# A change to a kernel

A Trainium2 kernel in raw Bass. Each change is traced through the code before it is run; then its result is given, and at the end why.

## The inputs

From the reference program:

~~~python
kernel_name = 'mk_prb_d1_jaxref_r8_0bf9f9'
~~~

The reference program's inputs, by name, type and shape:

~~~text
L0_attn_hidden_states: float32 [2, 1024, 512]
L0_attn_W_in: float32 [2048, 512]
L0_attn_conv_w: float32 [1024, 4]
L0_attn_conv_b: float32 [1024]
L0_attn_Wx: float32 [64, 1024]
L0_attn_dt_ln_w: float32 [32]
L0_attn_b_ln_w: float32 [16]
L0_attn_c_ln_w: float32 [16]
L0_attn_Wdt: float32 [1024, 32]
L0_attn_dt_bias: float32 [1024]
L0_attn_A: float32 [1024, 16]
L0_attn_D_param: float32 [1024]
L0_attn_W_out: float32 [512, 1024]
L0_ffn_qweight_gu: uint32 [64, 2752]
L0_ffn_qzeros_gu: uint32 [4, 344]
L0_ffn_scales_gu: float32 [4, 2752]
L0_ffn_g_idx_gu: int32 [512]
L0_ffn_qweight_down: uint32 [172, 512]
L0_ffn_qzeros_down: uint32 [10, 64]
L0_ffn_scales_down: float32 [10, 512]
L0_ffn_g_idx_down: int32 [1376]
~~~

## The kernel

This version passes the check below. Parts that the changes do not touch are left out, as marked.

~~~python
from contextlib import ExitStack
import concourse.bass as bass
from concourse import mybir
ALU = mybir.AluOpType
ACT = mybir.ActivationFunctionType
F32 = mybir.dt.float32
F32R = mybir.dt.float32r
U32 = mybir.dt.uint32
I32 = mybir.dt.int32
P = 128
T = 512
HID = 512
KT = HID // P
D = 1024
NC = D // P
N = 16
R = 32
XP = R + 2 * N
TAPS = 4
HALO = TAPS - 1
F = 1376
NF = -(-F // P)
GROUP = 128
G_GU = HID // GROUP
G_D = F // GROUP
EPS_LN = 1e-5
EPS_RMS = 1e-6
PAIR = 2
SPC = N // PAIR
STEPS = NC * SPC
FIRST = 0
NA, NBR = 4, 3
NDA, NHB = 4, 4
NGATE = 4
NCV = 3
HEAD = 8
POOL_LAG = 3
SUM_LAG = 3
G_STEP = [-6, 0] + [9 + (26 * j) // 8 for j in range(NF - 2)]
UP_STEP = [s + 1 for s in G_STEP]
RES_STEP = [8, 8, 8, 8]
DOWN_STEP = [8, 11] + [s + 5 for s in G_STEP[2:]]
HIGH_STEP = [-3, 9] + [s + 2 for s in UP_STEP[2:]]
GATE_STEP = [-9, -7, -4, 4, 11, 20, 27, 37]
EARLY = -10
DTZ_STEP = [12 * q - 2 for q in range(1, NC // 2)]
LOAD_X_STEP = 9
LN_STEP = 30
XT_STEP = [39, 39, 40, 40]
U_STEP = [42 + (10 * c) // 7 for c in range(NC)]
WX_STEP = [s + 5 for s in U_STEP]
MS_STEP = 58
DTZ0_STEP = 60
WOUT_STEP = [SPC * (c + 1) + 5 for c in range(NC - 1)] + [5]
PREADD = [s % 4 != 3 for s in range(STEPS)]
def at(steps, s):
    return [n for n, x in enumerate(steps) if x == s]
def width(j):
    return min(P, F - j * P)
def block_items(s):
    return ([("g", j) for j in at(G_STEP, s)] + [("up", j) for j in at(UP_STEP, s)]
            + [("gate", c) for c in at(GATE_STEP, s)])
def items(s):
    order = block_items(s)
    for q in at(DTZ_STEP, s):
        order += [("dtz", 2 * q + 2), ("dtz", 2 * q + 3)]
    order += [("down", j) for j in at(DOWN_STEP, s)]
    order += [("xt", t) for t in at(XT_STEP, s)]
    order += [("u", c) for c in at(U_STEP, s)]
    if s == MS_STEP:
        order.append(("ms", 0))
    if s == DTZ0_STEP:
        order += [("dtz", 0), ("dtz", 1)]
    order += [("wout", c) for c in at(WOUT_STEP, s)]
    if s - STEPS >= EARLY:
        order += block_items(s - STEPS)
    return order
ITERATION = [*range(HEAD, STEPS), *range(HEAD)]
ALL_ITEMS = [x for s in ITERATION for x in items(s)]
AHEAD = {x for s in range(EARLY, HEAD) for x in block_items(s)} | {("wout", NC - 1)}
E_ORDER = [x for s in range(EARLY, STEPS) for x in block_items(s) if x[0] != "up"]
PSUM_ORDER = [x for x in ALL_ITEMS if x[0] not in ("down", "wout")]
RING_A = [x for x in ALL_ITEMS if x[0] in ("gate", "u", "wout")]
RING_B = [x for x in ALL_ITEMS if x[0] in ("g", "up", "down")]
PSUM_PRE = PSUM_ORDER.index(("xt", 0))
A_PRE, B_PRE = RING_A.index(("u", 0)), RING_B.index(("g", 0))
UNIT = {("u", c): c for c in range(NC)}
# ... lines 88 to 92 left out
UNITS = len(UNIT)
KIND = {n: kind for kind, n in UNIT.items()}
VEC_LINKS = 110
ACT_LINKS = 4
def build(nc, x, W_in, conv_w, conv_b, Wx, dt_ln_w, b_ln_w, c_ln_w, Wdt, dt_bias, A, D_param, W_out,
          qw_gu, qz_gu, sc_gu, idx_gu, qw_d, qz_d, sc_d, idx_d, consts, out):
    tokens = x.shape[0] * x.shape[1]
    BLOCKS = tokens // T
    PER_SEQ = x.shape[1] // T
# ... lines 102 to 106 left out
    with ctx:
        def sb(name, shape, dt=F32):
            return ctx.enter_context(nc.sbuf_tensor(name, shape, dt))
        def sem(name):
            return ctx.enter_context(nc.semaphore(name))
        units = nc.dram_tensor("weight_units", [UNITS, P, 2 * T], F32, kind="Internal").ap()
        bc_dram = nc.dram_tensor("bc_rows", [2 * N, T], F32, kind="Internal").ap()
        bc_all = sb("bc_all", [P, 2 * N * T])
        B_bc = bc_all[:, 0:N * T].rearrange("p (n t) -> p n t", n=N)
# ... lines 116 to 118 left out
        ssm = sb("ssm", [P, (NDA + NHB) * PAIR * T])
        dA = ssm[:, 0:NDA * PAIR * T].rearrange("p (b k t) -> p b k t", b=NDA, k=PAIR)
        hb = ssm[:, NDA * PAIR * T:].rearrange("p (b k t) -> p b k t", b=NHB, k=PAIR)
# ... lines 122 to 132 left out
        sp_l = sb("sp_l", [P, 2, T])
        delta = sb("delta", [P, 4, T])
# ... lines 135 to 141 left out
        ident = cst[:, 0:P]
# ... lines 143 to 151 left out
        dtb = sb("dtb", [P, NC])
        dpar = sb("dpar", [P, NC])
        lnw = sb("lnw", [P, 1])
        carry = sb("carry", [P, NC * N])
# ... lines 156 to 160 left out
        ps = ctx.enter_context(nc.psum_tensor("ps", [P, 8, T], F32))
        acc = ps[:, 0:4, :]
        PB = [ps[:, 4, :], ps[:, 5, :]]
        Y = ps[:, 6, :]
        M = ps[:, 7, :]
# ... lines 166 to 177 left out
        p_full = sem("p_full"); p_read = [sem("p_read0"), sem("p_read1")]
        exp_done = sem("exp_done"); dbu_done = sem("dbu_done"); scan_done = sem("scan_done")
        p_done = sem("p_done"); pair_added = sem("pair_added"); nsum_done = sem("nsum_done")
# ... lines 181 to 197 left out
        vec_link = sem("vec_link"); act_link = sem("act_link")
        def step_no(i, s):
            return STEPS * i + (STEPS + s + 1)
        def chunk_no(i, c):
            return NC * i + (NC + c + 1)
        def added_no(i, s):
            return sum(PREADD) * i + sum(PREADD[k] if k >= 0 else 0 for k in range(s + 1)) if s >= 0 else (
                sum(PREADD) * i - sum(PREADD[k] for k in range(STEPS + s + 1, STEPS)))
        def limit(base, m):
            return cst[:, base:base + 1] if m is FIRST else cst[:, bass.ds(m + base, 1)]
        def wait(eng, semaphore, count):
            if not (isinstance(count, int) and count <= 0):
                eng.wait_ge(semaphore, count)
        def iteration(i, kind):
            back = kind in AHEAD
            return (0, -1) if i is None else (i, -back)
        def psum_at(i, shift, kind):
            pos = PSUM_ORDER.index(kind)
            bank, size = pos % 2, len(PSUM_ORDER)
            per = len(range(bank, size, 2))
            prologue = len([k for k in range(PSUM_PRE, size) if k % 2 == bank])
            return (bank, size * i + (size * shift + size - PSUM_PRE + pos + 1),
                    per * i + (per * shift + prologue + pos // 2 + 1))
        def psum_use(i, kind):
            return psum_at(*iteration(i, kind), kind)
        def psum_free(eng, i, kind):
            bank, _, nth = psum_use(i, kind)
            wait(eng, p_read[bank], nth - 1)
        def fill(ring, pre, slots, i, shift, kind):
            pos = ring.index(kind)
            per = len(ring) // slots
            prologue = len([k for k in range(pre, len(ring)) if k % slots == pos % slots])
            return pos % slots, per * i + (per * shift + prologue + pos // slots + 1)
        def unit_slot(eng, i, kind):
            if kind in RING_A:
                slot, times = fill(RING_A, A_PRE, NA, *iteration(i, kind), kind)
                eng.wait_ge(a_full[slot], 16 * times)
                return ring_a, slot
            slot, times = fill(RING_B, B_PRE, NBR, *iteration(i, kind), kind)
            eng.wait_ge(b_full[slot], 16 * times)
            return ring_b, slot
        WORDS = 2 * F * KT
        win_tiles = [ssm[:, 0:NC * HID].rearrange("p (r h) -> p r h", r=NC), u]
        words = bc_all[:, 0:WORDS].bitcast(U32).rearrange("p (k f) -> p k f", k=KT)
        wout_nat = bc_all[:, WORDS:WORDS + HID // P * D].rearrange("p (f d) -> p f d", f=HID // P)
        dword_tiles = [u, wout_nat[:, 0:HID // P, 0:HID]]
        dwords = [dword_tiles[j // NC][:, j % NC, :].bitcast(U32) for j in range(NF)]
        didx = u_raw[:].rearrange("p b t -> p (b t)")[0:G_D, 0:F]
        sc_raw = ssm[0:G_GU, 0:2 * F]
        z_int = ssm[0:G_GU, 2 * F:4 * F].bitcast(U32)
        qz_raw = ssm[0:G_GU, 4 * F:4 * F + F // 4].bitcast(U32)
        gidx = ffn_e[0:G_GU, :]
        dsc_raw = ffn_u[0:G_D, :]
        dz_int = ffn_g[0:G_D, :].bitcast(U32)
        dqz_raw = gate[0:G_D, NGATE - 1, 0:HID // 8].bitcast(U32)
        wx_nat = delta[0:XP, 0:2, :].rearrange("p a t -> p (a t)")
        wdt_nat = du[:, 0, 0:NC * R].rearrange("p (c r) -> p c r", c=NC)
        LOW = 32
        xT_flat = xT[:].rearrange("p a k t -> p (a k t)")
        ra_flat = ring_a[:].rearrange("p s a t -> p (s a t)")
        rb_flat = ring_b[:].rearrange("p s a t -> p (s a t)")
        sc_parts, z_rows, pick = xT_flat[:, 0:2 * F], rb_flat[:, 0:2 * F], h_hl[:, 0, :]
        dsc_parts, dz_rows, dpick = y_hl[:, 0, :], h_hl[:, 1, :], ra_flat[:, 0:F]
        stage = [t.rearrange("p (a t) -> p a t", a=2) for t in
                 (xT_flat[:, 3 * 2 * T:4 * 2 * T], ra_flat[:, 2 * 2 * T:3 * 2 * T], ra_flat[:, 3 * 2 * T:4 * 2 * T],
                  delta[:, 2:4, :].bitcast(F32R).rearrange("p a t -> p (a t)"))]
        STAGES = len(stage)
        w_int, w_deq = [ud[:, 0, :], ud[:, 1, :]], [sp_l[:, 0, :], sp_l[:, 1, :]]
        ZEROED = 10
        lnx = [conv[:, 0, :], conv[:, 1, :], conv[:, 2, :], e_cg[:]]
        res_tile, out_tile = [conv[:, 2, :], e_cg[:]], [conv[:, 0, :], conv[:, 1, :]]
        DEQ = 3 * NC
        def unit_view(tile, n):
            kind, k = KIND[n]
            if kind in ("g", "up") and width(k) < P:
                return tile.rearrange("p a (k f) -> p a k f", k=KT)[:, :, :, 0:width(k)]
            if kind == "down":
                return tile[0:width(k)]
            return tile
        def unit_dram(n):
            return unit_view(units[n].rearrange("p (a t) -> p a t", a=2), n)
        def unit_used(sp, i, shift, kind):
            if kind[0] == "down":
                wait(sp, down_done, NF * i + (NF * shift + kind[1] + 1))
            elif kind == ("wout", NC - 1):
                wait(sp, wout_done, chunk_no(i, NC * shift + NC - 1))
            elif kind[0] == "wout":
                wait(sp, wout_done, chunk_no(i, NC * shift + kind[1]))
            else:
                wait(sp, p_full, psum_at(i, shift, kind)[1])
        def load_down_words(sp):
            full = F // P
            for r in range(8):
                for tile, lo, hi in ((dword_tiles[0], 0, NC), (dword_tiles[1], NC, full)):
                    sp.dma_start(tile[r:P:8, 0:hi - lo, :].bitcast(U32),
                                 qw_d[P // 8 * lo:P // 8 * hi, :].rearrange("(j w) f -> w j f", w=P // 8)
                                 ).then_inc(dwords_full, 16)
                sp.dma_start(dwords[full][r:F - full * P:8, :], qw_d[P // 8 * full:, :]).then_inc(dwords_full, 16)
        def out_project(pe, into_acc, i, c):
            _, slot = unit_slot(pe, i, ("wout", c % NC))
            pe.wait_ge(yl_ready, chunk_no(i, c))
            into_acc(ring_a, slot, P, y_hl, c == -1, wout_done)
        block = ctx.enter_context(nc.Block())
        @block.sync
        def _(sp):
            def load_x(m, block_no):
                for t in range(KT):
                    sp.dma_start(lnx[t], x_tok[block_no, t]).then_inc(ln_full, 16)
# ... lines 306 to 326 left out
            def load(i, shift, kind):
                ring, pre, slots, tile, full = ((RING_A, A_PRE, NA, ring_a, a_full) if kind in RING_A
                                                else (RING_B, B_PRE, NBR, ring_b, b_full))
                pos, n = ring.index(kind), UNIT[kind]
                before = pos - slots
                if shift and ring[before][0] == "wout" and before >= pre:
                    sp.wait_ge(full[pos % slots], 16 * fill(ring, pre, slots, 0, -1, ring[before])[1])
                elif not (shift and before < pre):
                    unit_used(sp, i, shift - (before < 0), ring[before])
                sp.dma_start(unit_view(tile[:, pos % slots].bitcast(F32), n), unit_dram(n)).then_inc(
                    full[pos % slots], 16)
            for kind in ALL_ITEMS[ALL_ITEMS.index(("u", 0)):]:
# ... lines 339 to 362 left out
        def _(pe):
            def parts3(psum, stat, mov, start, stop):
                for k, (a, b) in enumerate(((0, 0), (0, 1), (1, 0))):
                    last = nc.tensor.matmul(psum, stat(a), mov(b), start=start and k == 0, stop=stop and k == 2,
                                            skip_group_check=True)
                return last
# ... lines 369 to 414 left out
            def project(i, kind, bank, w):
                ring, slot = unit_slot(pe, i, kind)
                psum_free(pe, i, kind)
                for f in range(KT):
                    last = parts3(PB[bank][0:w, :], lambda a: ring[:, slot, a, f * P:f * P + w],
                                  lambda b: xT[:, b, f, :], f == 0, f == KT - 1)
                last.then_inc(p_full, 1)
            def into_acc(ring, slot, rows, hl, last_of_block, done):
                for t in range(KT):
                    last = parts3(acc[:, t, :], lambda a: hl[0:rows, a, t * P:(t + 1) * P],
                                  lambda b: ring[0:rows, slot, b, :], False, last_of_block)
                last.then_inc(done, 1)
            def transposes(i, t):
                kind = ("xt", t)
                bank, _, _ = psum_use(i, kind)
                psum_free(pe, i, kind)
                for f in range(KT):
                    last = nc.tensor.transpose(PB[bank][:, f * P:(f + 1) * P], lnx[t][:, f * P:(f + 1) * P], ident)
                last.then_inc(p_full, 1)
            def x_project(m, c):
                if c == 0:
                    wait(pe, xdn_ready, m)
                pe.wait_ge(u_ready, NC * m + (c + 1))
                last = nc.tensor.matmul(M[0:XP, :], WxT[:, c, :], u[:, c, :], start=(c == 0), stop=(c == NC - 1),
                                        skip_group_check=True)
                if c == NC - 1:
                    last.then_inc(wx_done, 1)
            def mean_squares(i, m):
                bank, _, _ = psum_use(i, ("ms", 0))
                psum_free(pe, i, ("ms", 0))
                pe.wait_ge(sq_ready, m + 1)
                nc.tensor.matmul(PB[bank], mean_m[0:XP, :], sp_l[0:XP, 0, :], start=True, stop=True,
                                 skip_group_check=True).then_inc(p_full, 1)
            def delta_rows(i, c, m):
                bank, _, _ = psum_use(i, ("dtz", c))
                psum_free(pe, i, ("dtz", c))
                if m is not None:
                    pe.wait_ge(xdn_ready, m + 1)
                nc.tensor.matmul(PB[bank], WdtT[:, c * P:(c + 1) * P], xdn[:], start=True, stop=True,
                                 skip_group_check=True).then_inc(p_full, 1)
            def state_sum(i, s):
                c, g = divmod(s, SPC)
                if PREADD[s]:
                    pe.wait_ge(pair_added, added_no(i, s))
                else:
                    pe.wait_ge(p_done, step_no(i, s))
                if g == 0:
                    pe.wait_ge(y_added, chunk_no(i, c - 1))
                pairs = 1 if PREADD[s] else PAIR
                for k in range(pairs):
                    last = nc.tensor.matmul(Y, ident, dA[:, s % NDA, k, :], start=(g == 0 and k == 0),
                                            stop=(g == SPC - 1 and k == pairs - 1), skip_group_check=True)
                last.then_inc(nsum_done, 1)
            def mlp(i, s):
                for kind in block_items(s):
                    bank, _, _ = psum_use(i, kind)
                    project(i, kind, bank, width(kind[1]) if kind[0] in ("g", "up") else P)
            def front(i, m, s):
                for t in at(XT_STEP, s):
                    if t == 0:
                        pe.wait_ge(ln_norm, m + 1)
                    transposes(i, t)
                for c in at(U_STEP, s):
                    if c == 0:
                        pe.wait_ge(xt_ready, KT * m + KT)
                    bank, _, _ = psum_use(i, ("u", c))
                    project(i, ("u", c), bank, P)
                for c in at(WX_STEP, s):
                    x_project(m, c)
                if s == MS_STEP:
                    mean_squares(i, m)
                if s == DTZ0_STEP:
                    delta_rows(i, 0, m)
                    delta_rows(i, 1, m)
            def step(i, s, first=False):
                if not first or s >= SUM_LAG:
                    state_sum(i, s - SUM_LAG)
                mlp(i, s)
                for q in at(DTZ_STEP, s):
                    delta_rows(i, 2 * q + 2, None)
                    delta_rows(i, 2 * q + 3, None)
                for t in at(RES_STEP, s):
                    if t == 0:
                        pe.wait_ge(out_evac, KT * i + KT)
                    pe.wait_ge(tok_full[t % 2], 16 * (2 * i + (t // 2 + 1)))
                    nc.tensor.matmul(acc[:, t, :], ident, res_tile[t % 2], start=True, stop=False,
                                     skip_group_check=True).then_inc(res_done, 1)
                for j in at(DOWN_STEP, s):
                    _, slot = unit_slot(pe, i, ("down", j))
                    pe.wait_ge(hl_ready, NF * i + (j + 1))
                    into_acc(ring_b, slot, width(j), h_hl, False, down_done)
                if s >= HEAD:
                    front(i, i + 1, s)
                for c in at(WOUT_STEP, s):
                    if c < NC - 1:
                        out_project(pe, into_acc, i, c)
                    elif not first:
                        out_project(pe, into_acc, i, -1)
                if s - STEPS >= EARLY:
                    mlp(i + 1, s - STEPS)
            for s in range(XT_STEP[0], STEPS):
                front(None, FIRST, s)
                if s - STEPS >= EARLY:
                    mlp(0, s - STEPS)
# ... lines 519 to 526 left out
        def _(act):
            links = [0, 0, 0]
            def link(ins, i):
                links[i is not None] += 1
                ins.then_inc(act_link, 1)
                n = links[i is not None]
                act.wait_ge(act_link, n if i is None else ACT_LINKS * i + (links[0] + n))
            act.dma_start(wx_nat, Wx).then_inc(wsmall_full, 16)
            act.dma_start(wdt_nat, Wdt.rearrange("(c p) r -> p c r", p=P)).then_inc(wsmall_full, 16)
# ... lines 536 to 550 left out
            def layer_norm(m):
                act.wait_ge(ln_stats, m + 1)
                for t in range(KT):
                    last = nc.scalar.activation(lnx[t], lnx[t], ACT.Identity, bias=nmr[:, t:t + 1],
                                                scale=rstd[:, t:t + 1])
                last.then_inc(ln_norm, 1)
# ... lines 557 to 574 left out
            def x_high(i, t):
                bank, full, _ = psum_use(i, ("xt", t))
                act.wait_ge(p_full, full)
                nc.scalar.copy(xT[:, 0, :, t * P:(t + 1) * P],
                               PB[bank].rearrange("p (k t) -> p k t", k=KT)).then_inc(xh_ready, 1)
            def u_evacuate(i, m, c):
                bank, full, _ = psum_use(i, ("u", c))
                act.wait_ge(p_full, full)
                if m is not FIRST or c >= NCV:
                    act.wait_ge(u_ready, NC * m + (c - NCV + 1))
                nc.scalar.copy(u_raw[:, c % NCV, HALO:], PB[bank])
                nc.scalar.activation(conv[:, c % NCV, :], PB[bank], ACT.Identity, bias=cb[:, c:c + 1],
                                     scale=cw[:, c, TAPS - 1:TAPS]).then_inc(p_read[bank], 1)
            def u_tanh(m, c):
                act.wait_ge(cv_ready, NC * m + (c + 1))
                if m is not FIRST or c >= 1:
                    act.wait_ge(u_ready, NC * m + c)
                nc.scalar.activation(e_cg[:], conv[:, c % NCV, :], ACT.Tanh).then_inc(ue_ready, 1)
            def squares(m):
                act.wait_ge(wx_done, m + 1)
                if m is not FIRST:
                    act.wait_ge(delta_ready, NC // 2 * m)
                nc.scalar.activation(sp_l[0:XP, 0, :], M[0:XP, :], ACT.Square).then_inc(sq_ready, 1)
            def root_mean(i, m):
                bank, full, _ = psum_use(i, ("ms", 0))
                act.wait_ge(p_full, full)
                nc.scalar.activation(sp_l[0:XP, 0, :], PB[bank][0:XP, :], ACT.Sqrt,
                                     bias=eps_rms[0:XP, :]).then_inc(p_read[bank], 1)
            def store_bc(m):
                act.wait_ge(xdn_ready, m + 1)
                act.dma_start(bc_dram, xdn[R:XP, :]).then_inc(bc_stored, 16)
            def softplus(i, q, pairs, chunks):
                if i is not None:
                    act.wait_ge(delta_ready, pairs)
                    act.wait_ge(du_ready, chunks)
                for c in (2 * q, 2 * q + 1):
                    bank, full, read = psum_use(i, ("dtz", c))
                    act.wait_ge(p_full, full)
                    nc.scalar.activation(delta[:, c % 4, :], PB[bank], ACT.Identity, bias=dtb[:, c:c + 1])
                    nc.scalar.activation(sp_l[:, c % 2, :], PB[bank], ACT.Abs,
                                         bias=dtb[:, c:c + 1]).then_inc(p_read[bank], 1)
                for c in (2 * q, 2 * q + 1):
                    bank, _, read = psum_use(i, ("dtz", c))
                    act.wait_ge(p_read[bank], read)
                link(nc.scalar.activation(sp_l[:], sp_l[:], ACT.Exp, scale=-1.0), i)
                nc.scalar.activation(sp_l[:], sp_l[:], ACT.Ln, bias=1.0).then_inc(sp_ready, 1)
            def skip(i, c):
                act.wait_ge(yl_ready, chunk_no(i, c - 2))
                act.wait_ge(u_ready, NC * i + (c + 1))
                nc.scalar.activation(ud[:, c % 2, :], u[:, c % NC, :], ACT.Copy,
                                     scale=dpar[:, c % NC:c % NC + 1]).then_inc(ud_ready, 1)
            def y_high(i, c):
                act.wait_ge(y_gated, chunk_no(i, c))
                act.wait_ge(wout_done, chunk_no(i, c - 1))
                nc.scalar.copy(y_hl[:, 0, :], ud[:, c % 2, :]).then_inc(yh_ready, 1)
            def broadcast(i, rows, tile, g, full):
                act.dma_start(tile[:, g * PAIR:(g + 1) * PAIR, :],
                              bc_dram[rows + g * PAIR:rows + (g + 1) * PAIR, :].partition_broadcast(P)
                              ).then_inc(full[g], 16)
            def rows(i, g):
                act.wait_ge(dbu_done, step_no(i, g - SPC))
                broadcast(i, 0, B_bc, g, bb_full)
                act.wait_ge(p_done, step_no(i, g - SPC))
                broadcast(i, N, C_bc, g, cb_full)
            def rows_leave(i, ts):
                for t in ts:
                    if t == 0:
                        act.wait_ge(u_ready, NC * i + NC)
                        act.wait_ge(wout_done, chunk_no(i, -1))
                    if t >= 2:
                        act.wait_ge(tok_out[t % 2], 32 * i)
                    nc.scalar.copy(out_tile[t % 2], acc[:, t, :]).then_inc(out_evac, 1)
                    act.wait_ge(out_evac, KT * i + (t + 1))
                    act.dma_start(out_tok[loop_block[0], t], out_tile[t % 2]).then_inc(tok_out[t % 2], 16)
            def tanh_buffer_free(i, kind):
                pos = E_ORDER.index(kind)
                before, n = E_ORDER[pos - 1]
                if before == "g":
                    wait(act, h_ready, NF * i + (n + 1 - NF * (pos == 0)))
                else:
                    act.wait_ge(gate_ready, chunk_no(i, n - NC * (pos == 0)))
            def mlp(i, s):
                for j in at(G_STEP, s - 1):
                    w = width(j)
                    bank, full, _ = psum_use(i, ("g", j))
                    act.wait_ge(p_full, full)
                    wait(act, hl_ready, NF * i + j)
                    tanh_buffer_free(i, ("g", j))
                    nc.scalar.activation(ffn_e[0:w, :], PB[bank][0:w, :], ACT.Tanh, scale=0.5)
                    nc.scalar.mul(ffn_g[0:w, :], PB[bank][0:w, :], 0.5).then_inc(p_read[bank], 1)
                for j in at(UP_STEP, s - 1):
                    w = width(j)
                    bank, full, _ = psum_use(i, ("up", j))
                    act.wait_ge(p_full, full)
                    nc.scalar.copy(ffn_u[0:w, :], PB[bank][0:w, :]).then_inc(p_read[bank], 1)
                for j in at(HIGH_STEP, s):
                    w = width(j)
                    act.wait_ge(h_ready, NF * i + (j + 1))
                    wait(act, down_done, NF * i + j)
                    nc.scalar.copy(h_hl[0:w, 0, :], ffn_u[0:w, :]).then_inc(hh_ready, 1)
                for c in at(GATE_STEP, s - 1):
                    bank, full, _ = psum_use(i, ("gate", c))
                    act.wait_ge(p_full, full)
                    tanh_buffer_free(i, ("gate", c))
                    act.wait_ge(y_gated, chunk_no(i, c - NGATE))
                    nc.scalar.activation(ffn_e[:], PB[bank], ACT.Tanh, scale=0.5)
                    nc.scalar.mul(gate[:, c % NGATE, :], PB[bank], 0.5).then_inc(p_read[bank], 1)
            def front(i, m, s):
                for t in at(XT_STEP, s - 1):
                    x_high(i, t)
                for c in at(U_STEP, s - 1):
                    u_evacuate(i, m, c)
                for c in at(U_STEP, s - 3):
                    u_tanh(m, c)
                if s == MS_STEP:
                    squares(m)
                    root_mean(i, m)
                if s == DTZ0_STEP:
                    store_bc(m)
                if s == DTZ0_STEP + 1:
                    softplus(i, 0, NC // 2 * m, NC * m - 2)
                if s == DTZ0_STEP + 2:
                    act.wait_ge(bc_stored, 16 * (m + 1))
                    rows(m, 0)
                    rows(m, 1)
            def step(i, s, first=False):
                c, g = divmod(s, SPC)
                if s + 2 < SPC:
                    rows(i, s + 2)
                if g == 0:
                    act.wait_ge(delta_ready, NC // 2 * i + (c // 2 + 1))
                act.wait_ge(nsum_done, step_no(i, s - NDA))
                for k in range(PAIR):
                    last = nc.scalar.activation(dA[:, s % NDA, k, :], delta[:, c % 4, :], ACT.Exp,
                                                scale=A_sb[:, c, g * PAIR + k:g * PAIR + k + 1])
                last.then_inc(exp_done, 1)
                if g == 6:
                    skip(i, c + 1)
                mlp(i, s)
                for q in at(DTZ_STEP, s - 1):
                    softplus(i, q + 1, NC // 2 * i + (q + 1), NC * i + max(2 * q, 1))
                if g == 4 and not (first and c == 0):
                    y_high(i, c - 1)
                if not first:
                    rows_leave(i, {6: (0, 1), 7: (2, 3)}.get(s, ()))
                if s == LN_STEP + 1:
                    layer_norm(i + 1)
                if s >= HEAD:
                    front(i, i + 1, s)
                if s - STEPS >= EARLY:
                    mlp(i + 1, s - STEPS)
            for k in range(STAGES):
                act.wait_ge(stored[k], 16 * len(range(k, UNITS, STAGES)))
            for s in range(XT_STEP[0], STEPS):
                front(None, FIRST, s)
                if s - STEPS >= EARLY:
                    mlp(0, s - STEPS)
            skip(0, 0)
            loop_block = [None]
            for s in range(HEAD):
                step(0, s, True)
# ... lines 736 to 747 left out
        def _(pool):
            for tile in (sc_parts, z_rows, pick, dsc_parts, dz_rows, dpick, WdtT[:], xdn[:], carry[:], halo[:]):
                nc.gpsimd.memset(tile.bitcast(F32), 0.0).then_inc(zeroed, 1)
            def rsqrt_var(m):
                pool.wait_ge(ln_var, m + 1)
                nc.gpsimd.tensor_tensor(rstd[:], rstd[:], minus_half.broadcast_to([P, KT]),
                                        ALU.pow).then_inc(ln_pow, 1)
            rsqrt_var(FIRST)
            for n in range(DEQ, UNITS):
                pool.wait_ge(prep_hi, n + 1)
                nc.gpsimd.tensor_tensor(unit_view(stage[n % STAGES][:, 1:2, :], n),
                                        unit_view(w_deq[n % 2].rearrange("p (a t) -> p a t", a=1), n),
                                        unit_view(stage[n % STAGES][:, 0:1, :], n).bitcast(F32),
                                        ALU.subtract).then_inc(prep_lo, 1)
            pool.sem_inc(dbu_done, STEPS)
            pool.sem_inc(yl_ready, NC)
            def y_low(i, c):
                pool.wait_ge(yh_ready, chunk_no(i, c))
                nc.gpsimd.tensor_tensor(y_hl[:, 1, :], ud[:, c % 2, :], y_hl[:, 0, :].bitcast(F32),
                                        ALU.subtract).then_inc(yl_ready, 1)
            def mlp(i, s):
                for j in at(HIGH_STEP, s):
                    w = width(j)
                    pool.wait_ge(hh_ready, NF * i + (j + 1))
                    nc.gpsimd.tensor_tensor(h_hl[0:w, 1, :], ffn_u[0:w, :], h_hl[0:w, 0, :].bitcast(F32),
                                            ALU.subtract).then_inc(hl_ready, 1)
            def pair_sum(i, s):
                if PREADD[s]:
                    pool.wait_ge(p_done, step_no(i, s))
                    nc.gpsimd.tensor_tensor(dA[:, s % NDA, 0, :], dA[:, s % NDA, 0, :], dA[:, s % NDA, 1, :],
                                            ALU.add).then_inc(pair_added, 1)
            def step(i, s, first=False):
                c, g = divmod(s, SPC)
                if g == 0:
                    pool.wait_ge(du_ready, NC * i + (c + 1))
                if c == 0:
                    pool.wait_ge(bb_full[g], 16 * (i + 1))
                pool.wait_ge(p_done, step_no(i, s - NHB))
                nc.gpsimd.tensor_tensor(hb[:, s % NHB, :, :], B_bc[:, g * PAIR:(g + 1) * PAIR, :],
                                        du[:, c % 2, :].unsqueeze(1).broadcast_to([P, PAIR, T]),
                                        ALU.mult).then_inc(dbu_done, 1)
                if not first or s >= POOL_LAG:
                    pair_sum(i, s - POOL_LAG)
                mlp(i, s)
                if g == 4 and not (first and c == 0):
                    y_low(i, c - 1)
                if s == LN_STEP:
                    rsqrt_var(i + 1)
                if s - STEPS >= EARLY:
                    mlp(i + 1, s - STEPS)
            for s in range(EARLY, 0):
                mlp(0, s)
            for s in range(HEAD):
                step(0, s, True)
            with pool.Fori(0, BLOCKS) as i:
                for s in range(HEAD, STEPS):
                    step(i, s)
# ... lines 805 to 807 left out
        def _(dve):
            links = [0, 0]
            def link(ins, i=None):
                links[i is not None] += 1
                ins.then_inc(vec_link, 1)
                n = links[i is not None]
                dve.wait_ge(vec_link, n if i is None else VEC_LINKS * i + (links[0] + n))
            def group_rows(idx, groups, tmp, pick_rows, n, parts):
                link(nc.vector.tensor_scalar(tmp, idx.bitcast(I32), 0.0, float(groups), ALU.is_lt, ALU.mult))
                link(nc.vector.tensor_tensor(tmp, tmp, idx.bitcast(I32), ALU.add))
                link(nc.vector.tensor_scalar(tmp, tmp, 0.0, float(groups - 1), ALU.max, ALU.min))
                for lo in range(parts):
                    link(nc.vector.tensor_scalar(pick_rows[LOW * lo:LOW * lo + groups, :], tmp,
                                                 row_col[0:groups, :], None, ALU.is_equal))
            def scale_rows(raw, zero_words, zeros, groups, parts, rows):
                zv = zeros.rearrange("g (w k) -> g w k", k=8)
                for k in range(8):
                    last = nc.vector.tensor_scalar(zv[:, :, k], zero_words, 4 * k, 15, ALU.logical_shift_right,
                                                   ALU.bitwise_and)
                link(last)
                nc.vector.tensor_scalar(rows[0:groups, :], zeros, 1.0, None, ALU.add)
                link(nc.vector.tensor_copy(parts[0:groups, :], raw))
                nc.vector.tensor_tensor(parts[LOW:LOW + groups, :], raw, parts[0:groups, :].bitcast(F32),
                                        ALU.subtract)
# ... lines 832 to 835 left out
            def low_part(n):
                dve.wait_ge(prep_hi, n + 1)
                nc.vector.tensor_tensor(stage[n % STAGES][:, 1, :], ps[:, n % 4, :],
                                        stage[n % STAGES][:, 0, :].bitcast(F32), ALU.subtract).then_inc(prep_lo, 1)
            def ln_statistics(i, m):
# ... lines 841 to 847 left out
                link(last, i)
                nc.vector.tensor_scalar(rstd[:], mv[:, :, 1], EPS_LN, None, ALU.add).then_inc(ln_var, 1)
                dve.wait_ge(ln_pow, m + 1)
                nc.vector.scalar_tensor_tensor(nmr[:], mv[:, :, 0], -1.0, rstd[:], ALU.mult,
# ... lines 852 to 864 left out
            for n in range(DEQ, UNITS):
# ... lines 866 to 870 left out
                if kind == "down":
# ... lines 872 to 875 left out
                    Z, S, W = ps[0:w, 4 + n % 4, :], ps[0:w, n % 4, :], w_deq[n % 2][0:w, :]
# ... lines 877 to 902 left out
            def x_low(i, t):
# ... lines 904 to 906 left out
                nc.vector.tensor_tensor(xT[:, 1, :, t * P:(t + 1) * P],
                                        PB[bank].rearrange("p (k t) -> p k t", k=KT),
                                        xT[:, 0, :, t * P:(t + 1) * P].bitcast(F32), ALU.subtract
                                        ).then_inc(p_read[bank], 1)
                if t == KT - 1:
                    for b in range(2):
                        _, _, read = psum_use(i, ("xt", KT - 2 + b))
                        dve.wait_ge(p_read[psum_use(i, ("xt", KT - 2 + b))[0]], read)
                    dve.sem_inc(xt_ready, KT)
            def taps(i, m, c):
                bank, _, read = psum_use(i, ("u", c))
                dve.wait_ge(p_read[bank], read)
                link(nc.vector.tensor_scalar(u_raw[:, c % NCV, 0:HALO], halo[:, c, :],
                                             limit(lim0, m), limit(lim0 + nlim, m),
# ... lines 921 to 928 left out
            def u_silu(i, m, c):
                dve.wait_ge(ue_ready, NC * m + (c + 1))
                if m is not FIRST:
                    dve.wait_ge(ud_ready, NC * m + (c + 1))
                nc.vector.scalar_tensor_tensor(u[:, c, :], e_cg[:], 1.0, conv[:, c % NCV, :], ALU.add,
                                               ALU.mult).then_inc(u_ready, 1)
            def norm_rows(i, m):
                bank, _, read = psum_use(i, ("ms", 0))
                dve.wait_ge(p_read[bank], read)
                if m is not FIRST:
                    dve.wait_ge(bc_stored, 16 * m)
                link(nc.vector.reciprocal(sp_l[0:XP, 0, :], sp_l[0:XP, 0, :]), i)
                nc.vector.scalar_tensor_tensor(xdn[0:XP, :], M[0:XP, :], lnw[0:XP, 0:1], sp_l[0:XP, 0, :],
                                               ALU.mult, ALU.mult).then_inc(xdn_ready, 1)
            def delta_pair(pairs, q=0):
                dve.wait_ge(sp_ready, pairs + 1)
                z = delta[:, q % 2 * 2:q % 2 * 2 + 2, :]
                nc.vector.scalar_tensor_tensor(z, z, 0.0, sp_l[:], ALU.max, ALU.add).then_inc(delta_ready, 1)
            def du_rows(c, chunks, pairs):
                if chunks is not FIRST:
                    dve.wait_ge(dbu_done, SPC * chunks + (STEPS - SPC))
                dve.wait_ge(delta_ready, pairs + 1)
                dve.wait_ge(u_ready, chunks + 1)
                nc.vector.tensor_tensor(du[:, c % 2, :], delta[:, c % 4, :], u[:, c, :],
                                        ALU.mult).then_inc(du_ready, 1)
            def keep_state(i, s):
                c, g = divmod(s % STEPS, SPC)
                dve.wait_ge(scan_done, step_no(i, s))
                n = c * N + g * PAIR
                return nc.vector.tensor_copy(carry[:, n:n + PAIR], hb[:, s % NHB, :, T - 1])
            def times_c(i, s):
                c, g = divmod(s, SPC)
                if c == 0:
                    dve.wait_ge(cb_full[g], 16 * (i + 1))
                nc.vector.tensor_tensor(dA[:, s % NDA, :, :], hb[:, s % NHB, :, :],
                                        C_bc[:, g * PAIR:(g + 1) * PAIR, :], ALU.mult).then_inc(p_done, 1)
            loop_block = [None]
            def mlp(i, s):
                for j in at(UP_STEP, s - 1):
                    w = width(j)
                    for kind in (("g", j), ("up", j)):
                        bank, _, read = psum_use(i, kind)
                        dve.wait_ge(p_read[bank], read)
                    link(nc.vector.scalar_tensor_tensor(ffn_g[0:w, :], ffn_e[0:w, :], 1.0, ffn_g[0:w, :],
                                                        ALU.add, ALU.mult), loop_block[0])
                    nc.vector.tensor_tensor(ffn_u[0:w, :], ffn_g[0:w, :], ffn_u[0:w, :],
                                            ALU.mult).then_inc(h_ready, 1)
                for c in at(GATE_STEP, s - 1):
                    bank, _, read = psum_use(i, ("gate", c))
                    dve.wait_ge(p_read[bank], read)
                    nc.vector.scalar_tensor_tensor(gate[:, c % NGATE, :], ffn_e[:], 1.0, gate[:, c % NGATE, :],
                                                   ALU.add, ALU.mult).then_inc(gate_ready, 1)
# ... lines 981 to 993 left out
            def gated_y(i, c):
                dve.wait_ge(nsum_done, step_no(i, SPC * (c + 1) - 1))
                dve.wait_ge(ud_ready, chunk_no(i, c))
                dve.wait_ge(gate_ready, chunk_no(i, c))
                nc.vector.tensor_tensor(ud[:, c % 2, :], Y, ud[:, c % 2, :], ALU.add).then_inc(y_added, 1)
                dve.wait_ge(y_added, chunk_no(i, c))
                nc.vector.tensor_tensor(ud[:, c % 2, :], ud[:, c % 2, :], gate[:, c % NGATE, :],
                                        ALU.mult).then_inc(y_gated, 1)
            def step(i, s, first=False):
                loop = None if first else loop_block[0]
                c, g = divmod(s, SPC)
                if g == 0:
                    states = carry[:, c * N:(c + 1) * N]
                    link(nc.vector.tensor_scalar(states, states, limit(lim0, i), limit(lim0 + nlim, i), ALU.min,
                                                 ALU.max), loop)
                if g == 3 and not (first and c == 0):
                    gated_y(i, c - 1)
                dve.wait_ge(exp_done, step_no(i, s))
                dve.wait_ge(dbu_done, step_no(i, s))
                before = not first or s >= 1
                for k in range(PAIR):
                    if k == 1 and before:
                        keep_state(i, s - 1).then_inc(vec_link, 1)
                        links[loop is not None] += 1
                        mark = links[loop is not None]
                    n = c * N + g * PAIR + k
                    last = nc.vector.tensor_tensor_scan(hb[:, s % NHB, k, :], dA[:, s % NDA, k, :],
                                                        hb[:, s % NHB, k, :], carry[:, n:n + 1],
                                                        ALU.mult, ALU.add)
                last.then_inc(scan_done, 1)
                if before:
                    dve.wait_ge(vec_link, mark if loop is None else VEC_LINKS * loop + (links[0] + mark))
                    times_c(i, s - 1)
                mlp(i, s)
                for q in at(DTZ_STEP, s - 2):
                    delta_pair(NC // 2 * i + (q + 1), q + 1)
                if g == 5 and c < NC - 1:
                    du_rows(c + 1, NC * i + (c + 1), NC // 2 * i + (c + 1) // 2)
                if s == LN_STEP:
                    ln_statistics(i, i + 1)
                if s >= HEAD:
                    front(i, i + 1, s)
                if s - STEPS >= EARLY:
                    mlp(i + 1, s - STEPS)
            for s in range(XT_STEP[0], STEPS):
                front(None, FIRST, s)
                if s - STEPS >= EARLY:
                    mlp(0, s - STEPS)
# ... lines 1042 to 1051 left out
_INS = ["L0_attn_hidden_states", "L0_attn_W_in", "L0_attn_conv_w", "L0_attn_conv_b", "L0_attn_Wx",
# ... lines 1053 to 1056 left out
def constants(batch, length):
    import numpy as np
    per = length // T
    blocks = batch * per
    mean = np.zeros((P, P), np.float32)
    for lo, hi in ((0, R), (R, R + N), (R + N, XP)):
        mean[lo:hi, lo:hi] = 1.0 / (hi - lo)
    limits = [0.0 if m % per == 0 else 3.0e38 for m in range(blocks + 1)]
    cols = [np.eye(P, dtype=np.float32), mean, np.arange(P, dtype=np.float32)[:, None],
            np.full((P, 1), -0.5, np.float32), np.full((P, 1), EPS_RMS, np.float32)]
    cols += [np.tile(np.array([v], np.float32), (P, 1)) for v in limits + [-v for v in limits]]
    return np.concatenate(cols, axis=1)
def kernel(**inputs):
# ... lines 1070 to 1074 left out
    for name in _INS:
        a = np.ascontiguousarray(inputs[name])
        arrays[name] = a
        args.append(nc.dram_tensor(name, a.shape, mybir.dt.from_np(a.dtype), kind="ExternalInput").ap())
    shape = arrays[_INS[0]].shape
    arrays["consts"] = constants(shape[0], shape[1])
    args.append(nc.dram_tensor("consts", arrays["consts"].shape, F32, kind="ExternalInput").ap())
    args.append(nc.dram_tensor("out", shape, F32, kind="ExternalOutput").ap())
# ... lines 1083 to 1086 left out
~~~

## The check

Each version is built for the chip and then run in the instruction-level simulator with its race detector on. The run must end, and the outputs must be finite and agree with the reference within bounds. A version can fail by a data race, a semaphore race, a deadlock, NaN or inf, wrong values, a read of memory that it has not written, or a refusal by the build. The simulator fills memory that was never written with NaN and refuses most reads of bytes that still belong to an earlier tile. The race detector takes semaphore waits and drains, with what follows from them, as order. Queue order serves between TensorE's matmuls and transposes, except in the row-tile case below; on another engine it does not order a compute instruction's write after an earlier compute instruction's read, whatever the distance. It also counts as data races, when nothing orders them, two engines on one PSUM bank and 32-partition quadrant, reads included; two matmuls from different row tiles of one tiling mode into one bank and quadrant; and two Pool instructions in which different Q7 cores both read or both write the same 16 partitions, the cores being counted from each operand's start partition. A wait on an engine's compute instruction covers its earlier compute instructions. Most reads of SBUF or PSUM bytes last written under another tensor's name are refused, padding included.

## Change 1, to the kernel above

~~~diff
--- before.py
+++ after.py
@@ -29,8 +29,8 @@
 SPC = N // PAIR
 STEPS = NC * SPC
 FIRST = 0
-NA, NBR = 4, 3
-NDA, NHB = 4, 4
+NA, NBR = 3, 3
+NDA, NHB = 6, 3
 NGATE = 4
 NCV = 3
 HEAD = 8
@@ -53,6 +53,10 @@
 DTZ0_STEP = 60
 WOUT_STEP = [SPC * (c + 1) + 5 for c in range(NC - 1)] + [5]
 PREADD = [s % 4 != 3 for s in range(STEPS)]
+DA_SLOT = [s % NDA for s in range(STEPS)]
+HB_SLOT = [s % NHB for s in range(STEPS - 1)] + [1]
+def since(slots, s):
+    return next(d for d in range(1, STEPS) if slots[s - d] == slots[s])
 def at(steps, s):
     return [n for n, x in enumerate(steps) if x == s]
 def width(j):
@@ -62,8 +66,8 @@
             + [("gate", c) for c in at(GATE_STEP, s)])
 def items(s):
     order = block_items(s)
-    for q in at(DTZ_STEP, s):
-        order += [("dtz", 2 * q + 2), ("dtz", 2 * q + 3)]
+    for k in (0, 1):
+        order += [("dtz", 2 * q + 2 + k) for q in at(DTZ_STEP, s - k)]
     order += [("down", j) for j in at(DOWN_STEP, s)]
     order += [("xt", t) for t in at(XT_STEP, s)]
     order += [("u", c) for c in at(U_STEP, s)]
@@ -259,7 +263,8 @@
         sc_parts, z_rows, pick = xT_flat[:, 0:2 * F], rb_flat[:, 0:2 * F], h_hl[:, 0, :]
         dsc_parts, dz_rows, dpick = y_hl[:, 0, :], h_hl[:, 1, :], ra_flat[:, 0:F]
         stage = [t.rearrange("p (a t) -> p a t", a=2) for t in
-                 (xT_flat[:, 3 * 2 * T:4 * 2 * T], ra_flat[:, 2 * 2 * T:3 * 2 * T], ra_flat[:, 3 * 2 * T:4 * 2 * T],
+                 (xT_flat[:, 3 * 2 * T:4 * 2 * T], ra_flat[:, 2 * 2 * T:3 * 2 * T],
+                  ssm[:, (NDA + NHB - 1) * 2 * T:].bitcast(F32R),
                   delta[:, 2:4, :].bitcast(F32R).rearrange("p a t -> p (a t)"))]
         STAGES = len(stage)
         w_int, w_deq = [ud[:, 0, :], ud[:, 1, :]], [sp_l[:, 0, :], sp_l[:, 1, :]]
@@ -462,7 +467,7 @@
                     pe.wait_ge(y_added, chunk_no(i, c - 1))
                 pairs = 1 if PREADD[s] else PAIR
                 for k in range(pairs):
-                    last = nc.tensor.matmul(Y, ident, dA[:, s % NDA, k, :], start=(g == 0 and k == 0),
+                    last = nc.tensor.matmul(Y, ident, dA[:, DA_SLOT[s], k, :], start=(g == 0 and k == 0),
                                             stop=(g == SPC - 1 and k == pairs - 1), skip_group_check=True)
                 last.then_inc(nsum_done, 1)
             def mlp(i, s):
@@ -490,9 +495,9 @@
                 if not first or s >= SUM_LAG:
                     state_sum(i, s - SUM_LAG)
                 mlp(i, s)
-                for q in at(DTZ_STEP, s):
-                    delta_rows(i, 2 * q + 2, None)
-                    delta_rows(i, 2 * q + 3, None)
+                for k in (0, 1):
+                    for q in at(DTZ_STEP, s - k):
+                        delta_rows(i, 2 * q + 2 + k, None)
                 for t in at(RES_STEP, s):
                     if t == 0:
                         pe.wait_ge(out_evac, KT * i + KT)
@@ -603,16 +608,16 @@
             def store_bc(m):
                 act.wait_ge(xdn_ready, m + 1)
                 act.dma_start(bc_dram, xdn[R:XP, :]).then_inc(bc_stored, 16)
-            def softplus(i, q, pairs, chunks):
+            def softplus_in(i, c, pairs, chunks):
                 if i is not None:
                     act.wait_ge(delta_ready, pairs)
                     act.wait_ge(du_ready, chunks)
-                for c in (2 * q, 2 * q + 1):
-                    bank, full, read = psum_use(i, ("dtz", c))
-                    act.wait_ge(p_full, full)
-                    nc.scalar.activation(delta[:, c % 4, :], PB[bank], ACT.Identity, bias=dtb[:, c:c + 1])
-                    nc.scalar.activation(sp_l[:, c % 2, :], PB[bank], ACT.Abs,
-                                         bias=dtb[:, c:c + 1]).then_inc(p_read[bank], 1)
+                bank, full, _ = psum_use(i, ("dtz", c))
+                act.wait_ge(p_full, full)
+                nc.scalar.activation(delta[:, c % 4, :], PB[bank], ACT.Identity, bias=dtb[:, c:c + 1])
+                nc.scalar.activation(sp_l[:, c % 2, :], PB[bank], ACT.Abs,
+                                     bias=dtb[:, c:c + 1]).then_inc(p_read[bank], 1)
+            def softplus(i, q):
                 for c in (2 * q, 2 * q + 1):
                     bank, _, read = psum_use(i, ("dtz", c))
                     act.wait_ge(p_read[bank], read)
@@ -692,7 +697,9 @@
                 if s == DTZ0_STEP:
                     store_bc(m)
                 if s == DTZ0_STEP + 1:
-                    softplus(i, 0, NC // 2 * m, NC * m - 2)
+                    softplus_in(i, 0, NC // 2 * m, NC * m - 2)
+                    softplus_in(i, 1, NC // 2 * m, NC * m - 2)
+                    softplus(i, 0)
                 if s == DTZ0_STEP + 2:
                     act.wait_ge(bc_stored, 16 * (m + 1))
                     rows(m, 0)
@@ -703,16 +710,19 @@
                     rows(i, s + 2)
                 if g == 0:
                     act.wait_ge(delta_ready, NC // 2 * i + (c // 2 + 1))
-                act.wait_ge(nsum_done, step_no(i, s - NDA))
+                act.wait_ge(nsum_done, step_no(i, s - since(DA_SLOT, s)))
                 for k in range(PAIR):
-                    last = nc.scalar.activation(dA[:, s % NDA, k, :], delta[:, c % 4, :], ACT.Exp,
+                    last = nc.scalar.activation(dA[:, DA_SLOT[s], k, :], delta[:, c % 4, :], ACT.Exp,
                                                 scale=A_sb[:, c, g * PAIR + k:g * PAIR + k + 1])
                 last.then_inc(exp_done, 1)
                 if g == 6:
                     skip(i, c + 1)
                 mlp(i, s)
-                for q in at(DTZ_STEP, s - 1):
-                    softplus(i, q + 1, NC // 2 * i + (q + 1), NC * i + max(2 * q, 1))
+                for k in (0, 1):
+                    for q in at(DTZ_STEP, s - 1 - k):
+                        softplus_in(i, 2 * q + 2 + k, NC // 2 * i + (q + 1), NC * i + max(2 * q, 1))
+                for q in at(DTZ_STEP, s - 3):
+                    softplus(i, q + 1)
                 if g == 4 and not (first and c == 0):
                     y_high(i, c - 1)
                 if not first:
@@ -774,7 +784,7 @@
             def pair_sum(i, s):
                 if PREADD[s]:
                     pool.wait_ge(p_done, step_no(i, s))
-                    nc.gpsimd.tensor_tensor(dA[:, s % NDA, 0, :], dA[:, s % NDA, 0, :], dA[:, s % NDA, 1, :],
+                    nc.gpsimd.tensor_tensor(dA[:, DA_SLOT[s], 0, :], dA[:, DA_SLOT[s], 0, :], dA[:, DA_SLOT[s], 1, :],
                                             ALU.add).then_inc(pair_added, 1)
             def step(i, s, first=False):
                 c, g = divmod(s, SPC)
@@ -782,8 +792,8 @@
                     pool.wait_ge(du_ready, NC * i + (c + 1))
                 if c == 0:
                     pool.wait_ge(bb_full[g], 16 * (i + 1))
-                pool.wait_ge(p_done, step_no(i, s - NHB))
-                nc.gpsimd.tensor_tensor(hb[:, s % NHB, :, :], B_bc[:, g * PAIR:(g + 1) * PAIR, :],
+                pool.wait_ge(p_done, step_no(i, s - since(HB_SLOT, s)))
+                nc.gpsimd.tensor_tensor(hb[:, HB_SLOT[s], :, :], B_bc[:, g * PAIR:(g + 1) * PAIR, :],
                                         du[:, c % 2, :].unsqueeze(1).broadcast_to([P, PAIR, T]),
                                         ALU.mult).then_inc(dbu_done, 1)
                 if not first or s >= POOL_LAG:
@@ -955,12 +965,12 @@
                 c, g = divmod(s % STEPS, SPC)
                 dve.wait_ge(scan_done, step_no(i, s))
                 n = c * N + g * PAIR
-                return nc.vector.tensor_copy(carry[:, n:n + PAIR], hb[:, s % NHB, :, T - 1])
+                return nc.vector.tensor_copy(carry[:, n:n + PAIR], hb[:, HB_SLOT[s], :, T - 1])
             def times_c(i, s):
                 c, g = divmod(s, SPC)
                 if c == 0:
                     dve.wait_ge(cb_full[g], 16 * (i + 1))
-                nc.vector.tensor_tensor(dA[:, s % NDA, :, :], hb[:, s % NHB, :, :],
+                nc.vector.tensor_tensor(dA[:, DA_SLOT[s], :, :], hb[:, HB_SLOT[s], :, :],
                                         C_bc[:, g * PAIR:(g + 1) * PAIR, :], ALU.mult).then_inc(p_done, 1)
             loop_block = [None]
             def mlp(i, s):
@@ -1017,15 +1027,15 @@
                         links[loop is not None] += 1
                         mark = links[loop is not None]
                     n = c * N + g * PAIR + k
-                    last = nc.vector.tensor_tensor_scan(hb[:, s % NHB, k, :], dA[:, s % NDA, k, :],
-                                                        hb[:, s % NHB, k, :], carry[:, n:n + 1],
+                    last = nc.vector.tensor_tensor_scan(hb[:, HB_SLOT[s], k, :], dA[:, DA_SLOT[s], k, :],
+                                                        hb[:, HB_SLOT[s], k, :], carry[:, n:n + 1],
                                                         ALU.mult, ALU.add)
                 last.then_inc(scan_done, 1)
                 if before:
                     dve.wait_ge(vec_link, mark if loop is None else VEC_LINKS * loop + (links[0] + mark))
                     times_c(i, s - 1)
                 mlp(i, s)
-                for q in at(DTZ_STEP, s - 2):
+                for q in at(DTZ_STEP, s - 4):
                     delta_pair(NC // 2 * i + (q + 1), q + 1)
                 if g == 5 and c < NC - 1:
                     du_rows(c + 1, NC * i + (c + 1), NC // 2 * i + (c + 1) // 2)
~~~

### Trace

1. Hunks in order.
 - Constants: `NA` 4→3, `NDA` 4→6, `NHB` 4→3. This resizes `ring_a` use, `dA`, `hb` and `ssm`.
 - New lists `DA_SLOT`, `HB_SLOT` and the function `since`.
 - `items`: the second dtz of each pair in `DTZ_STEP` moves one step later in `PSUM_ORDER`.
 - `stage[2]` moves from ring_a slot 3 to the last slot of `ssm`.
 - `state_sum`, `pair_sum`, `keep_state`, `times_c`, the scan, the exp and the B multiply index through the new lists.
 - PE issues `delta_rows` over two steps.
 - ACT: `softplus` splits into `softplus_in` (DTZ+1, DTZ+2) and `softplus` (DTZ+3).
 - The ACT `nsum_done` and Pool `p_done` waits use `since`.
 - DVE: `delta_pair` moves from DTZ+2 to DTZ+4.

2. Ring A. It holds 8 gate, 8 u and 8 wout units, 24 in all. With `NA` = 3, `per = len(ring) // slots` = 8 and 24 % 3 = 0, so `pos % slots` stays the same slot in every iteration. `dpick` takes `ra_flat[:, 0:F]`, columns 0 to 1375, and stage[1] takes 2048 to 3071. They are disjoint and inside three slots.

3. `ssm` is now 9·2·512 = 9216 columns, and stage[2] covers 8192 to 9215. The preparation tiles in `ssm` end at 4096 (`win_tiles`) and at 4F + F/4 = 5848 (`qz_raw`). No overlap. Could Pool overwrite the stage (hb slot 2, step 2) before its store has read it? Pool's step 0 waits `du_ready`. That follows `delta_ready`, then `sp_ready`, and ACT reaches `sp_ready` only after `act.wait_ge(stored[k], ...)`. Closed by that wait. Net SBUF growth is 4 KiB for `ssm`, offset by the 4 KiB ring_a slot, if the left-out `ring_a` declaration follows `NA`.

4. hb slots. Steps 60, 61, 62, 63 use 0, 1, 2, 1, and steps 0, 1, 2, 3 use 0, 1, 2, 0. `since` gives 2 for step 63, 4 for step 0, 2 for step 1, 4 for step 2 and 3 for step 3. Step 63 waits `p_done` of 61, issued by DVE in step 62, which needs only dbu 62. Step 1 waits `p_done` of the previous 63, issued in DVE step 0, which needs only dbu 0. No cycle. `keep_state(s-1)` precedes `times_c(s-1)` on DVE, so `p_done` covers its read too. The negative index -1 selects element 63 (slot 1), the right one.

5. dA slots. 64 % 6 = 4, so steps 60 to 63 use 0 to 3 and the next 0 to 3 use them again. `since` is 4 for steps 0 to 3, 10 for steps 4 and 5, and 6 after that. Step 4 waits for step 58 of the previous iteration, whose slot is 58 % 6 = 4. `nsum_done` follows `pair_added` or `p_done`, so the readers on Pool, DVE and PE are covered.

6. PSUM order. DTZ_STEP is 10, 22, 34. Around the first: up 2 and dtz 2 in step 10, then gate 4 and dtz 3 in step 11. The PE loop issues in that order. ACT evacuates up 2 then dtz 2 in step 11, gate 4 then dtz 3 in step 12. dtz 2 and dtz 3 now share a bank, being two positions apart. PE's `psum_free` for dtz 3 needs the read count of dtz 2, given in ACT step 11. In `softplus` both `p_read` waits name reached counts, and they cover both Abs writes before Exp reads `sp_l`.

7. Does the wider dA distance uncover the reuse of `delta`? dtz 7 writes slot 3 in ACT step 36, and exp 31 on ACT read that slot. The exp wait in step 36 reaches nsum 30, which follows `p_done` of 30 and so DVE's `exp_done` wait for 31: that covers it. ACT queue order alone does not close a write after a read under the check. Besides, the p_full of dtz 7 comes from PE step 35, after `state_sum(i, 32)`, which follows `p_done` of 32 and so DVE's `exp_done` waits for 31 and 32. `act.wait_ge(p_full, full)` closes it too.

8. The later `delta_pair` must still precede its consumers. `for q in at(DTZ_STEP, s - 4)` fires at s = 14, 26, 38. ACT needs pair 1 at step 16: `delta_ready` ≥ 4i + 2, supplied in step 14, in time. The other consumer is DVE's own `if g == 5 and c < NC - 1: du_rows(c + 1, ..., NC // 2 * i + (c + 1) // 2)`.

9. By hand for i = 0. Step 5 (c = 0): `du_rows(1, 1, 0)` waits `delta_ready` ≥ 1, met by pair 0 from the prologue. Step 13 (c = 1, g = 5): `du_rows(2, 2, 1)` executes `dve.wait_ge(delta_ready, pairs + 1)`, that is ≥ 2. The increment to 2 belongs to `delta_pair(1, 1)`, issued by DVE in step 14, behind this wait in the same instruction stream. Before the change it was issued in step 12, ahead of it.

10. Could another increment raise the count to 2? The only printed increment is in `delta_pair`. The DVE `front` definition is left out. The counts (`4i + c // 2 + 1` on ACT at g == 0, `NC // 2 * m` in `squares`) leave exactly one increment per iteration for pair 0, with no seed. A front call for m = 1 would supply pair 0 of the next block only after step 60. So nothing releases DVE.

11. Remaining trips: chunk 4 is needed at step 29 and pair 2 arrives at 26. Chunk 6 is needed at step 45 and pair 3 arrives at 38. Only the first pair is late, by one step, but it is met in the first trip of the loop. `VEC_LINKS` and `ACT_LINKS` keep their counts, since no link was added or removed.

12. Forecast: the slot remapping, the moved stage and the delta reuse all close. DVE should stop for good in step 13 of block 0, waiting for an increment it would itself produce in step 14. ACT, Pool and PE should then stall on scan results. This holds on every schedule, so a hang is expected.

Verdict before the run: it deadlocks (chance of passing: 3 in 100).

### Result

The version deadlocked.

~~~text
DeadlockException: Deadlock detected!
simulate(): machine quiescent with 10 timeline(s) still parked — deadlock:
  Core 0: DVE waits for an instruction of its own.
  The program has branches, so an instruction said to be still to come may never run.
  Core 0: DVE is stuck at I-5302 (RegisterAlu, just before kernel.py:962): delta_ready (Sem158) is 1 and must be >= 2. DVE I-5329 (TensorScalarPtr, kernel.py:956) would add 1, but comes 14 instructions after this wait, on the same engine; 3 more instructions would add to it.
  Core 0: SP is stuck at I-380 (DMACopy, kernel.py:341): p_full (Sem131) is 31 and must be >= 32. PE I-1287 (Matmult, kernel.py:371) adds 1 on each pass of its loop, and PE is stuck in that loop at I-1468; 50 more instructions would add to it.
  Core 0: PL is stuck at I-4177 (TensorTensor, kernel.py:782): hh_ready (Sem168) is 3 and must be >= 4. ACT I-3026 (TensorCopy, kernel.py:679) adds 1 on each pass of its loop, and ACT is stuck in that loop at I-3143; 10 more instructions would add to it.
  Core 0: PE is stuck at I-1468 (Matmult, kernel.py:470): pair_added (Sem138) is 10 and must be >= 11. PL I-4121 (TensorTensor, kernel.py:787) adds 1 on each pass of its loop, and PL is stuck in that loop at I-4177; 47 more instructions would add to it.
  Core 0: ACT is stuck at I-3143 (EventSemaphore, just before kernel.py:679): h_ready (Sem167) is 3 and must be >= 4. DVE I-5260 (TensorTensor, kernel.py:984) adds 1 on each pas
~~~

## Trying a fix

Step 9 found this fault. The message's DVE wait for `delta_ready` >= 2 at value 1 is `du_rows(2, 1, 1)` with its `pairs + 1`, and the TensorScalarPtr 14 instructions later is `delta_pair(1, 1)`, made late by `s - 4`.

~~~diff
--- before.py
+++ after.py
@@ -1036,5 +1036,5 @@
                     times_c(i, s - 1)
                 mlp(i, s)
-                for q in at(DTZ_STEP, s - 4):
+                for q in at(DTZ_STEP, s - 3):
                     delta_pair(NC // 2 * i + (q + 1), q + 1)
                 if g == 5 and c < NC - 1:
~~~

`delta_pair` now runs in DVE steps 13, 25 and 37, and in step 13 it stands before `du_rows`. Its `sp_ready` comes from ACT's `softplus` in the same step. ACT gets there after its exp, needing from DVE only work issued earlier, such as `gate_ready` of step 12, so no cycle appears. No link or count changes. The remaining risk lies in later loop passes, in the three-slot ring A and the new dA and hb slots, hidden so far by the hang. Chance of passing: 85 in 100.

The patched version passed the check.

The run confirms that DVE gets past step 13 and that the version passes the check; it was not run on a chip. The stuck call is `du_rows(2, 2, 1)`, as step 9 writes it, not `du_rows(2, 1, 1)`: its second argument is `NC * i + (c + 1)`, which is 2 for c = 1 and i = 0. The patch cures the fault by program order on DVE and drops no wait. It gives up one of the two steps by which the change delayed `delta_pair`, so DVE meets `sp_ready` in the step in which ACT issues `softplus`. Running `du_rows` at g == 6 instead looks possible, untested.

## Why change 1 failed

A wait cannot be met by an instruction that stands behind it on its own engine. That follows from the code and is what the message reports. The Trainium skill's page on debugging hangs names an unsatisfiable set of semaphore waits as a cause of hangs, and its page on PSUM calls VectorE's queue strict FIFO. Before the change, program order on DVE protected these lines. A chip would hang as well (not run).

The trace in hindsight. The forecast was right. Steps 8 and 9 decided it, with 14 against 13. One false piece stands in step 12: "ACT, Pool and PE should then stall on scan results". ACT waits on `h_ready`, for a product that DVE's `mlp` issues in step 14; Pool waits on ACT through `hh_ready`, and PE on Pool through `pair_added`. Step 10 leaned on the left-out DVE `front` for the pair 0 increment; the printed count of 1 settles that doubt. Step 3's space remark rests on the left-out `ring_a` declaration. The failing run stopped early, so it does not itself test the slot remapping of steps 4 and 5; the patched version, which leaves those lines unchanged, passed.

To carry over. When a software-pipelined schedule delays the instruction that increments a semaphore, list every wait on that count, including those on the producing engine itself, and compare the issue steps for each trip, and within one step the order of the lines: 14 behind 13 hangs; 12 does not, nor does 13 where the producer's line stands first.
